# A change to a kernel

A Trainium2 kernel in raw Bass. Each change is traced through the code before it is run; then its result is given, and at the end why.

## The inputs

The reference program's inputs, by name, type and shape:

~~~text
x: float32 [32, 32, 512]
ctx_1024: float32 [32, 257, 512]
mask_1x1xSxS2_ik0: int32 [1, 1, 32, 257]
L0_xattn_Wq: float32 [512, 512]
L0_xattn_bq: float32 [512]
L0_xattn_Wk: float32 [512, 512]
L0_xattn_bk: float32 [512]
L0_xattn_Wv: float32 [512, 512]
L0_xattn_bv: float32 [512]
L0_xattn_Wo: float32 [512, 512]
L0_xattn_bo: float32 [512]
L0_attn_Wq: float32 [512, 512]
L0_attn_bq: float32 [512]
L0_attn_Wk: float32 [512, 512]
L0_attn_bk: float32 [512]
L0_attn_Wv: float32 [512, 512]
L0_attn_bv: float32 [512]
L0_ffn_W1: float32 [8, 512, 2048]
L0_ffn_W2: float32 [8, 2048, 512]
L0_ffn_Wg: float32 [512, 8]
L0_ffn_bg: float32 [8]
~~~

## The kernel

This version passes the check below. Parts that the changes do not touch are left out, as marked.

~~~python
from contextlib import ExitStack
from itertools import count
import concourse.bass as bass
from concourse import mybir
F32 = mybir.dt.float32
F16 = mybir.dt.float16
I32 = mybir.dt.int32
U32 = mybir.dt.uint32
ALU = mybir.AluOpType
ACT = mybir.ActivationFunctionType
AX_X = mybir.AxisListType.X
P = 128
B, S, D = 32, 32, 512
L = 257
H = 16
DK = D // H
KC = D // P
HC = P // DK
T = B * S
NT = T // P
# ... lines 21 to 35 left out
NF = D // 2
HT = NT // 2
# ... lines 38 to 48 left out
def perceiver_block(nc, i, out):
    ctx = ExitStack()
    with ctx:
        def sem(name):
            return ctx.enter_context(nc.semaphore(name))
        KB = 1024
        arena = ctx.enter_context(nc.sbuf_tensor("arena", [P, 204 * KB // 4], F32))
        banks = [ctx.enter_context(nc.psum_tensor(f"bank{n}", [P, 512], F32)) for n in range(8)]
        BA, BB, BC, BD, BE, BF, BG, BH = banks
        PROJ_BANKS = (BA, BB, BE)
        SCORE_BANKS = (BC, BD, BF, BH)
        HALF = P // 2
        TR_BANKS = (BF, BG, BH, BE)
        FIRST_PROJ = (BA, BB, BE, BC, BD, BA, BB, BC)
        Q_BANKS = (BA, BB, BA, BB, BA, BB, BA, BG)
        FOLD_BANKS = (BC, BA, BD, BB)
        H_BANKS = (BA, BB, BE, BF)
        FIRST_BANKS = (BG, BH, BA, BB)
        def size(shape, dt):
            n = 2 if dt == F16 else 4
            for x in shape:
                n *= x
            return n
        def view(off, shape, dt, parts=P):
            n = size(shape, dt)
            assert off % 4 == 0 and n % 4 == 0 and off + n <= 204 * KB, (off, n)
            a = arena[0:parts, off // 4:(off + n) // 4]
            if dt != F32:
                a = a.bitcast(dt)
            if len(shape) > 1:
                names = [f"d{k}" for k in range(len(shape))]
                a = a.rearrange(f"p ({' '.join(names)}) -> p {' '.join(names)}",
                                **{k: v for k, v in zip(names, shape)})
            return a
        class Region:
            def __init__(self, start, end):
                self.at, self.end = start, end
            def take(self, shape, dt, parts=P):
                v = view(self.at, shape, dt, parts)
                self.at += -(-size(shape, dt) // 32) * 32
                assert self.at <= self.end, (self.at, self.end)
                return v
        keep = Region(0, 28 * KB)
        x_tok = keep.take([NT, D], F32)
        ident = keep.take([P], F32)
# ... lines 94 to 100 stand in the diff
        minus_half = keep.take([NT], F32)
        shift = keep.take([NT], F32)
        rstd = keep.take([NT], F32)
        score_sums = keep.take([PAIRS], F32)
        sums_scaled = keep.take([PAIRS], F32)
        recip = keep.take([PAIRS], F32)
        row_max = keep.take([PAIRS], F32)
        neg_max = keep.take([PAIRS], F32)
        diag = keep.take([PAIRS], F32, parts=LAST_ROWS)
        own_head = keep.take([2], F32)
        dft_bias = keep.take([KC, 4], F32)
        lhs_bind = keep.take([3, 2, B], F32)
        bind_sums = keep.take([4, 2, B], F32)
        perm = keep.take([NT, CAP], F16)
        slot_iota = keep.take([CAP], F32)
        tri16 = keep.take([P], F16)
        ones16 = keep.take([P], F16)
        wg_stage = keep.take([KC, E], F32)
        wg_hl = [keep.take([KC, E], F16) for _ in range(2)]
        bg_bc = keep.take([E], F32)
        rank_order = keep.take([E], F32)
        tok_ids = keep.take([NT, 2], F16)
        own_ids = keep.take([NT, E, 2], F16)
        own_rank = keep.take([NT], F32)
        id_offset = keep.take([2], F32)
        logits, is_max, score, slot_of = (keep.take([NT, E], F32) for _ in range(4))
        onehot16 = keep.take([NT, E], F16)
        top, top2 = (keep.take([NT], F32) for _ in range(2))
        most = keep.take([1], F32)
        more_rounds = keep.take([1], I32)
        ids = [keep.take([E, 2], I32), keep.take([E, 2], I32, parts=CB)]
        quarter_ids = keep.take([E, 2], I32)
        quarter_offset = keep.take([2], F32)
        ab_stage = keep.take([2, 2, 4], F32)
        ab_sd = keep.take([2, 2, 4], F32)
        ab = [keep.take([2, 2, 4], F16) for _ in range(2)]
        xa = Region(28 * KB, 204 * KB)
        q_off = xa.at
        qT = [xa.take([KC, T], F16) for _ in range(2)]
        wk_off = xa.at
        wk = [xa.take([KC, D], F16) for _ in range(2)]
        wv = [xa.take([KC, D], F16) for _ in range(2)]
        wo_off = xa.at
        wo = [xa.take([KC, D], F16) for _ in range(2)]
        attT = [xa.take([KC, T], F16) for _ in range(2)]
        lnT = attT
        stage_off = xa.at
        ctx_stage = [xa.take([KC, PB * LM], F32) for _ in range(2)]
        ctx_all = xa.take([4, KC, PB * LM], F16)
        ctx_hl = [[ctx_all[:, 2 * n + z] for z in range(2)] for n in range(2)]
        kT_off = xa.at
        kT = [xa.take([KC, PB, L + 1], F16) for _ in range(2)]
        v_hl = [xa.take([PB * 2, D], F16) for _ in range(2)]
        q_bd = [xa.take([KC, PB, HALF], F16) for _ in range(2)]
        sm_off = xa.at
        sm = xa.take([PAIRS, L], F32)
        p_off = xa.at
        p_rows = [xa.take([P_BLOCKS * P], F16) for _ in range(PB)]
        p_hl = [[z[:, n * KC * LM:(n + 1) * KC * LM].rearrange("p (c x) -> p c x", c=KC) for z in p_rows] for n in range(2)]
        p_last = [z[:, 2 * KC * LM:2 * KC * LM + LAST_ROWS].rearrange("p (r n j) -> p r n j", r=2, n=2) for z in p_rows]
        pt_off = xa.at
        pT = [xa.take([P_BLOCKS, P], F16) for _ in range(PB)]
        p_last_f = xa.take([PAIRS], F32)
        vl_all = xa.take([STEPS, P], F16, parts=LAST_ROWS)
        vl_cur = xa.take([PAIRS, P], F16)
        att_st = [xa.take([KC, PB, 2, S], F16) for _ in range(2)]
        klast = [xa.take([KC, B], F16) for _ in range(2)]
        ctxl_stage = xa.take([KC, B], F32)
        ctxl = [xa.take([KC, B], F16) for _ in range(2)]
        bk_col = xa.take([KC], F32)
# ... lines 171 to 176 stand in the diff
        vlast = [view(sm_off + 2 * KB + n * 256, [P], F16) for n in range(2)]
        bv_stage = view(sm_off + 2 * KB + 512, [KC, P], F32)
        W_HALF = 4 * KB
        wt_off = 204 * KB - 7 * W_HALF
        assert wt_off >= xa.at
        a_at = [wt_off + (1 + 2 * n) * W_HALF for n in range(3)]
        wt_stage = [view(a, [KC, D], F32) for a in a_at]
        wt_a = [view(a, [2, D], F32) for a in a_at]
        wt_b = [view(a + W_HALF, [2, D], F32) for a in a_at]
        wt_sum = view(wt_off, [2, D], F32)
        wt = [[[view(base + n * W_HALF // 2, [2, D], F16) for n in range(2)] for base in (a_at[k] + W_HALF, a_at[k])]
              for k in range(3)]
        xhat0 = view(wt_off, [NT, D], F32)
        wk_stage, wv_stage = ctx_stage[1], wt_stage[2]
        wq = [view(a_at[2] + n * W_HALF, [KC, D], F16) for n in range(2)]
        wq_stage = view(p_off, [KC, D], F32)
        wo_stage = wt_sum
        xhat1 = view(q_off, [NT, D], F32)
        ln1T = [[view(wk_off + (half * 2 + n) * 4 * KB, [KC, D], F16) for n in range(2)] for half in range(2)]
        fa = Region(stage_off, 204 * KB)
        dft_off = fa.at
        dft = [fa.take([2, 2, NF], F16) for _ in range(2)]
        idft = fa.take([KC, NF], F32)
        wf_off = fa.at
        wf = [[fa.take([KC, D], F16) for _ in range(2)] for _ in range(3)]
        assert fa.at <= kT_off
        spec_off = fa.at
        spec = [[fa.take([KC, D], F32) for _ in range(2)] for _ in range(3)]
        after_spec = fa.at
        prod = view(dft_off, [2, D], F32)
        PW = KC * 512
        PIECE = 8 * KB
        e_stage = ([view((172 + 8 * n) * KB, [PW], F32) for n in range(4)]
                   + [view(q_off + n * PIECE, [PW], F32) for n in range(4)])
        assert q_off + 4 * PIECE <= wo_off
        def is_first(n):
            return isinstance(n, int) and n == 0
        def piece_stage(n, k):
            return k % 4 if is_first(n) else k
        def piece_landed(n, k):
# ... lines 217 to 236 left out
        ctx_landed0 ctx_landed1 dft_landed idft_landed wt_landed0 wt_landed1 wt_landed2 ab_landed out_landed
# ... lines 238 to 242 left out
        products unbound irfft_ps x2_done chain_dve chain_pool pool_waits
# ... lines 244 to 253 left out
        def from_zero(count):
            return max(count, 0) if isinstance(count, int) else count
# ... lines 256 to 263 left out
        def _(sp):
# ... lines 265 to 268 left out
            sp.dma_start(x_tok[:, 0:2], i["x_t"][:, 0:2]).then_inc(s["x_landed0"], 16)
            sp.dma_start(x_tok[:, 2:HT], i["x_t"][:, 2:HT]).then_inc(s["x_landed1"], 16)
# ... lines 271 to 278 left out
            sp.dma_start(x_tok[:, HT:NT], i["x_t"][:, HT:NT]).then_inc(s["x_landed2"], 16)
# ... lines 280 to 292 left out
            for rows, n in ((0, 0), (PAIRS, 0), (2 * PAIRS, 1), (3 * PAIRS, 1)):
                sp.dma_start(vl_all[rows:rows + PAIRS],
                             i["vlast_dram"][n].rearrange("(t b) (c x) -> (b c) t x", b=PB, c=KC)
                             ).then_inc(s["vl_landed"], 16)
            def load_mixing(n):
                sp.dma_start(wt_stage[n], i["awt"][n].rearrange("p k c d -> p (k c) d")).then_inc(s[f"wt_landed{n}"], 16)
            sp.wait_ge(s["tr_ps"], NT)
            load_mixing(0)
            load_mixing(1)
            def p_transposed(m):
                for b in range(PB):
                    if m == 0 and b == 1:
                        sp.wait_ge(s["q_lo"], 2 * KC)
                    sp.wait_ge(s["p_lo"], m * 8 + (4 + 4 * b))
                    sp.wait_ge(s["p_last_ready"], m * 2 + (1 + b))
                    if m > 0:
                        sp.wait_ge(s["pv_ps"], m * 2 - 1 + b)
                    sp.dma_start_transpose(pT[b], p_rows[b]).then_inc(s[f"pt_landed{b}"], 16)
            def load_ctx(st, par):
                sp.wait_ge(s["split_lo"], st - 1)
                sp.dma_start(ctx_stage[par], i["ctx_t"][st]).then_inc(s[f"ctx_landed{par}"], 16)
            for m in range(STEPS):
                p_transposed(m)
                if m + 3 < STEPS:
                    load_ctx(m + 3, (m + 1) % 2)
                if m == 1:
                    sp.wait_ge(s["q_ps"], 2 * KC)
                    load_mixing(2)
                    for src, dst in ((i["slot_iota"], slot_iota), (i["tri16"], tri16), (i["ones16"], ones16),
                                     (i["wg"], wg_stage), (i["bg"].partition_broadcast(P), bg_bc),
                                     (i["rank_order"], rank_order), (i["tok_ids"], tok_ids),
                                     (i["id_offset"], id_offset), (i["quarter_offset"], quarter_offset)):
                        sp.dma_start(dst, src).then_inc(s["gate_landed"], 16)
                if m in OUT_STEPS:
                    n = OUT_STEPS.index(m)
                    sp.wait_ge(s["w_lo"], 2 + n)
                    sp.wait_ge(s["wt_lo"], 6)
                    sp.dma_start(wo_stage, i["wo_t"][:, 2 * n:2 * n + 2]).then_inc(s[f"wo_landed{n}"], 16)
                if m + 3 == STEPS:
                    sp.wait_ge(s["split_lo"], STEPS)
                    for n in range(2):
                        sp.dma_start(dft[n], i["dft16"][n]).then_inc(s["dft_landed"], 16)
# ... lines 335 to 340 stand in the diff
                sp.dma_start(e_stage[at], src[bass.ds(e * 4 + k % 4, 1)].rearrange("a p x -> p (a x)")
                             ).then_inc(s[f"e_landed{at}"], 16)
            sp.wait_ge(s["fold_ps"], 3 * KC)
            sp.wait_ge(s["pv_free"], STEPS * PB)
            for k in range(PIECES - 1):
                sp.wait_ge(s["e_lo"], from_zero(k - 3))
                load_piece(0, 0, k)
            l2_rows = i["l2_dram"].rearrange("(h t p) (n d) -> h n p t d", h=2, p=P, n=2)
            for half in range(2):
                sp.wait_ge(s["l2_lo"], half * HT + HT)
                for n in range(2):
                    sp.dma_start(l2_rows[half, n], l2_hl[half][n]).then_inc(s["l2_stored"], 16)
            sp.wait_ge(s["e_lo"], PIECES - 4)
            load_piece(0, 0, PIECES - 1)
            sp.wait_ge(s["x2_done"], NT)
            sp.dma_start(i["x2_dram"].rearrange("(t p) d -> p t d", p=P), x_tok).then_inc(s["x2_stored"], 16)
            for k in range(PIECES):
                if k < 4:
                    sp.wait_ge(s["e_lo"], k + 5)
                if k == 4:
                    sp.wait_ge(s["l2_stored"], 64)
                    sp.wait_ge(s["xs_done"], 2)
                load_piece(1, 1, k)
            def expert_pieces(n, e):
                for k in range(PIECES):
                    sp.wait_ge(s["e_lo"], n * PIECES + (k - 7))
                    load_piece(n, e, k)
            with sp.Fori(2, E) as e:
                expert_pieces(e, e)
            sp.wait_ge(s["routed"], 1)
            with sp.If(sp.value_load(more_rounds[0:1, 0:1], min_val=0, max_val=1) > 0):
                with sp.Fori(1, ROUNDS) as r:
                    with sp.Fori(0, E) as e:
                        expert_pieces(r * E + e, e)
        @block.gpsimd
        def _(pool):
            g = nc.gpsimd
            def power(n):
# ... lines 379 to 399 left out
            def last_keys(m, b):
# ... lines 401 to 406 left out
                both = p_last_f[:, js].unsqueeze(1).broadcast_to((P, 2, KC))
# ... lines 408 to 412 left out
            def queries_of(st):
# ... lines 414 to 416 left out
                for n in range(2):
# ... lines 418 to 420 left out
                    for b in range(PB):
                        g.tensor_tensor(q_bd[n][:, :, b, :].rearrange("p c (r q) -> p c r q", r=2),
                                        qT[n][:, :, bass.ds(st * (PB * S) + b * S, S)].unsqueeze(2)
                                        .broadcast_to((P, KC, 2, S)),
                                        own_head.unsqueeze(1).unsqueeze(3).broadcast_to((P, KC, 2, S)), ALU.mult)
                    last = g.tensor_copy(kT[n][:, :, :, LM], klast[n][:, :, bass.ds(st * PB, PB)])
                last.then_inc(s["q_ready"], 1)
            def last_values(m):
# ... lines 429 to 433 left out
                g.tensor_tensor(vl_cur[0:LAST_ROWS],
                                vl_all[:, bass.ds(m, 1), :].broadcast_to((LAST_ROWS, PAIRS, P)),
                                diag.unsqueeze(2).broadcast_to((LAST_ROWS, PAIRS, P)), ALU.mult
# ... lines 437 to 488 left out
            pool.wait_ge(s["unbound"], 4)
# ... lines 490 to 544 left out
        def _(act):
# ... lines 546 to 563 left out
            def query(n):
                act.wait_ge(s["q_ps"], n + 1)
                act.wait_ge(s["q_lo"], from_zero(n - 1))
# ... lines 567 to 579 left out
            def first_step():
# ... lines 581 to 600 left out
                for rows in (B, 2 * B):
                    hi(vl_cur[rows:rows + 1].rearrange("p (b c) x -> p b c x", b=PB),
                       bv_stage[rows:rows + 1].unsqueeze(1).broadcast_to((1, PB, KC, P)), SX).then_inc(s["bv_hi"], 1)
# ... lines 604 to 635 left out
            def step(st, par, landed, cur=True, nxt=True, mixing=None):
# ... lines 637 to 670 left out
                if cur:
                    act.wait_ge(s["att_copied"], from_zero(st * (2 * HC) - 2 * HC))
# ... lines 673 to 708 left out
            for n, (m, c, half) in enumerate(SPEC_ORDER):
# ... lines 710 to 712 left out
                a.activation(spec[m][half][:, c, :], (BC, BD)[n % 2][:], ACT.Identity,
# ... lines 714 to 722 left out
            act.wait_ge(s["unbound"], 2)
# ... lines 724 to 726 left out
            for t in LN_GROUPS[5]:
                a.activation(l2_f[:, t, :], x_tok[:, t, :], ACT.Identity, bias=shift[:, t:t + 1],
                             scale=rstd[:, t:t + 1]).then_inc(s["l2_normal"], 1)
                l2_split(t)
            act.wait_ge(s["unbound"], 4)
# ... lines 732 to 739 left out
            def expert(n, prev=True, nxt=True):
                for k in range(FC // 2):
                    act.wait_ge(s["h_ps"], n * 8 + k + 1)
                    act.wait_ge(s["h_lo"], from_zero(n * 8 + k - 3))
# ... lines 744 to 774 left out
        def _(dve):
# ... lines 776 to 779 left out
            def variances(ts, scale=1.0):
                for t in ts:
                    last = v.bn_aggr(mean_var[:, t, :], stats[:, t, :])
                last.then_inc(s["chain_dve"], 1)
                dve.wait_ge(s["chain_dve"], next(chain))
                v.tensor_scalar(var_eps[:, ts[0]:ts[-1] + 1], mean_var[:, ts[0]:ts[-1] + 1, 1], EPS, scale, ALU.add,
                                ALU.mult).then_inc(s["ln_var"], 1)
            def normalise(n, dst):
                dve.wait_ge(s["ln_rstd"], n + 1)
                for t in LN_GROUPS[n]:
                    v.tensor_scalar(dst[:, t, :], x_tok[:, t, :], mean_var[:, t, 0:1], rstd[:, t:t + 1],
# ... lines 791 to 799 left out
            def token_stats(half):
                for t in LN_GROUPS[half]:
                    dve.wait_ge(s[f"x_landed{min(t // 2, 2)}"], 16)
                    last = v.bn_stats(stats[:, t, :], x_tok[:, t, :])
# ... lines 804 to 818 left out
            def scores(st, j):
                bank = SCORE_BANKS[j % 4]
                dve.wait_ge(s["s_ps"], st * PAIRS + j + 1)
                v.scalar_tensor_tensor(sm[:, j, :], bank[:, 0:L], bank[:, L:L + 1], mask_bias,
                                       ALU.add, ALU.add).then_inc(s["s_free"], 1)
# ... lines 824 to 843 left out
            def first_step():
                v.memset(fill, 1.0).then_inc(s["fill_ready"], 1)
# ... lines 846 to 859 left out
                k_bias = [kT[n][:, :, :, L] for n in range(2)]
                bk_all = bk_col.unsqueeze(2).broadcast_to((P, KC, PB))
# ... lines 862 to 865 left out
                v.tensor_scalar(mask_bias, mask_int, 0.0, NEG, ALU.is_equal, ALU.mult)
# ... lines 867 to 876 left out
                v.tensor_tensor(ab_sd[:, 0], ab_stage[:, 0], ab_stage[:, 1], ALU.add)
# ... lines 878 to 884 left out
                rows = slice(2 * B, 2 * B + 1)
                own = vl_cur[rows].rearrange("p (b c) x -> p b c x", b=PB)
                lo(own, bv_stage[rows].unsqueeze(1).broadcast_to((1, PB, KC, P)), SX, own).then_inc(s["bv_lo"], 1)
# ... lines 888 to 913 left out
            def add_bias(n):
                dve.wait_ge(s["bias_landed"], 16)
                v.tensor_tensor(x_tok[:, n], x_tok[:, n], bias_tile, ALU.add).then_inc(s["x_biased"], 1)
            def weight_sums(k):
                dve.wait_ge(s[f"wt_landed{k}"], 16)
                v.tensor_tensor(wt_sum, wt_a[k], wt_b[k], ALU.add).then_inc(s["wt_sums"], 1)
                dve.wait_ge(s["wt_sums"], 2 * k + 1)
                v.tensor_tensor(wt_b[k], wt_a[k], wt_b[k], ALU.subtract).then_inc(s["wt_sums"], 1)
            def weight_half_sums(k):
                dve.wait_ge(s["wt_sums"], 2 * k + 2)
                for n, (dst, z) in enumerate(((wt_a[k], wt_sum), (wt_sum, wt_b[k]))):
                    if n:
                        dve.wait_ge(s["wt_halves"], 2 * k + 1)
                    v.tensor_tensor(dst[:, 0], z[:, 0], z[:, 1], ALU.add)
# ... lines 928 to 1003 left out
            def x1(t):
                dve.wait_ge(s["wo_ps"], t + 1)
                v.scalar_tensor_tensor(x_tok[:, t, :], (BE, BF, BA, BB)[t % 4][:], 1.0 / (SX * SW), x_tok[:, t, :],
                                       ALU.mult, ALU.add).then_inc(s["x1_done"], 1)
                dve.wait_ge(s["x1_done"], t + 1)
                return v.bn_stats(stats[:, t, :], x_tok[:, t, :])
# ... lines 1010 to 1030 left out
            def bind(half, parity):
                bs = slice(half * (B // 2), (half + 1) * (B // 2))
                k_, v_ = (spec[m][half][:, 2 * parity:2 * parity + 2] for m in (1, 2))
                by_batch = prod.rearrange("p r (b q) -> p r b q", q=S)
                done = BIND_PRODUCTS[half][parity]
                dve.wait_ge(s["spec_done"], BIND_SPECTRA[half][parity])
                v.tensor_tensor(prod, k_, v_, ALU.mult).then_inc(s["products"], 1)
                dve.wait_ge(s["products"], done + 1)
                v.reduce_sum(bind_sums[:, 0:2, parity, bs], by_batch, AX_X).then_inc(s["products"], 1)
                dve.wait_ge(s["products"], done + 2)
                v.tensor_tensor(prod[:, 0], k_[:, 0], v_[:, 1], ALU.mult)
                v.tensor_tensor(prod[:, 1], k_[:, 1], v_[:, 0], ALU.mult).then_inc(s["products"], 1)
                dve.wait_ge(s["products"], done + 3)
                v.reduce_sum(bind_sums[:, 2:4, parity, bs], by_batch, AX_X).then_inc(s["products"], 1)
                dve.wait_ge(s["products"], done + 4)
                at = (slice(None), parity, bs)
                v.tensor_tensor(a1[at], rr[at], ii[at], ALU.subtract)
                v.tensor_tensor(a2[at], ri[at], ir[at], ALU.add)
                last = v.tensor_tensor(b2[at], ii[at], rr[at], ALU.subtract)
                if parity == 0:
                    last.then_inc(s["chain_dve"], 1)
                    dve.wait_ge(s["chain_dve"], next(chain))
                    at = (slice(0, 1), 0, bs)
                    v.tensor_copy(a1[at], rr[at])
                    v.tensor_copy(b2[at], ii[at])
                    last = v.memset(a2[at], 0.0)
                last.then_inc(s["chain_dve"], 1)
                dve.wait_ge(s["chain_dve"], next(chain))
            def unbind(half, parity):
                bs = slice(half * (B // 2), (half + 1) * (B // 2))
                def over_tokens(z):
                    return z[:, parity, bs].unsqueeze(2).broadcast_to((P, B // 2, S))
                def part(m, r):
                    return spec[m][half][:, 2 * parity + r].rearrange("p (b q) -> p b q", q=S)
                n = half * 2 + parity
                dve.wait_ge(s["spec_done"], UNBIND_SPECTRA[half][parity])
                for r, (c0, c1) in enumerate(((a1, a2), (a2, b2))):
                    v.tensor_tensor(part(1, r), part(0, 0), over_tokens(c0), ALU.mult)
                    v.tensor_tensor(prod[:, r].rearrange("p (b q) -> p b q", q=S), part(0, 1), over_tokens(c1), ALU.mult
                                    ).then_inc(s["products"], 1)
                for r in range(2):
                    dve.wait_ge(s["products"], UNBIND_PRODUCTS[half][parity] + 1 + r)
                    last = v.tensor_tensor(part(1, r), part(1, r), prod[:, r].rearrange("p (b q) -> p b q", q=S), ALU.add)
                last.then_inc(s["unbound"], 1)
# ... lines 1075 to 1080 stand in the diff
                v.tensor_tensor(both, both, even.unsqueeze(1).broadcast_to((P, 2, NF)), ALU.add
                                ).then_inc(s["chain_dve"], 1)
                dve.wait_ge(s["chain_dve"], next(chain))
                v.tensor_tensor(both[:, 0], both[:, 0], odd, ALU.add)
                v.tensor_tensor(both[:, 1], both[:, 1], odd, ALU.subtract).then_inc(s["x2_done"], 1)
                dve.wait_ge(s["x2_done"], t + 1)
                return v.bn_stats(stats[:, t, :], x_tok[:, t, :])
            def l2_lo(t):
                dve.wait_ge(s["l2_hi"], t + 1)
                v.tensor_tensor(l2_tile(1, t), l2_f[:, t, :], l2_tile(0, t), ALU.subtract).then_inc(s["l2_lo"], 1)
            piece_lo(0, 0)
            bind(0, 0)
            tokens_lo(ln1T_tile, NT, range(HT, NT))
            unbind(0, 0)
            piece_lo(0, 1)
            bind(0, 1)
            unbind(0, 1)
            piece_lo(0, 2)
            bind(1, 0)
            for t in range(HT):
                last = x2(t)
            last.then_inc(s["chain_dve"], 1)
            dve.wait_ge(s["chain_dve"], next(chain))
            variances(LN_GROUPS[4], SX ** -2)
            dve.wait_ge(s["wg_split"], 1)
            lo(wg_hl[1], wg_stage, SG, wg_hl[0]).then_inc(s["wg_split"], 1)
            normalise(4, l2_f)
            bind(1, 1)
            unbind(1, 0)
            unbind(1, 1)
            for n, (t, u) in ((5, LN_GROUPS[5]), (6, LN_GROUPS[6])):
                x2(t)
                x2(u).then_inc(s["chain_dve"], 1)
                dve.wait_ge(s["chain_dve"], next(chain))
                variances((t, u), SX ** -2)
                if n == 5:
                    dve.wait_ge(s["ln_rstd"], n + 1)
                    v.scalar_tensor_tensor(shift[:, t:u + 1], mean_var[:, t:u + 1, 0], -1.0, rstd[:, t:u + 1],
                                           ALU.mult, ALU.mult).then_inc(s["l2_shift"], 1)
# ... lines 1120 to 1124 left out
            def by_tile(z):
                return z.unsqueeze(1).broadcast_to((P, NT, E))
            def by_expert(z):
                return z.unsqueeze(2).broadcast_to((P, NT, E))
            dve.wait_ge(s["logits_ps"], 1)
            v.scalar_tensor_tensor(
                logits, BC[:, 0:NT * E].rearrange("p (t e) -> p t e", e=E), 1.0 / (SX * SG), by_tile(bg_bc),
                ALU.mult, ALU.add).then_inc(s["chain_dve"], 1)
# ... lines 1133 to 1143 left out
            v.tensor_tensor(own_ids, onehot16.unsqueeze(3).broadcast_to((P, NT, E, 2)),
                            tok_ids.unsqueeze(2).broadcast_to((P, NT, E, 2)), ALU.mult).then_inc(s["own_done"], 1)
            dve.wait_ge(s["rank_ps"], 1)
            v.scalar_tensor_tensor(slot_of, BD[:, 0:NT * E].rearrange("p (t e) -> p t e", e=E), 1.0, onehot16,
                                   ALU.add, ALU.mult).then_inc(s["chain_dve"], 1)
# ... lines 1149 to 1151 left out
            def slots(rank):
                for half in range(2):
                    ts = slice(half * HT, (half + 1) * HT)
                    v.tensor_tensor(perm[:, ts], slot_iota.unsqueeze(1).broadcast_to((P, HT, CAP)),
                                    rank[:, ts].unsqueeze(2).broadcast_to((P, HT, CAP)), ALU.is_equal
# ... lines 1157 to 1167 left out
            def take_ids(r):
                dve.wait_ge(s["ids_ps"], r + 1)
                v.tensor_tensor(ids[0], BH[:, 0:2 * E].rearrange("p (e n) -> p e n", n=2),
                                id_offset.unsqueeze(1).broadcast_to((P, E, 2)), ALU.add)
                v.tensor_tensor(ids[1], BH[0:CB, 2 * E:4 * E].rearrange("p (e n) -> p e n", n=2),
                                id_offset[0:CB].unsqueeze(1).broadcast_to((CB, E, 2)), ALU.add)
                v.scalar_tensor_tensor(quarter_ids, BH[:, 2 * E:4 * E].rearrange("p (e n) -> p e n", n=2), float(KC),
                                       quarter_offset.unsqueeze(1).broadcast_to((P, E, 2)), ALU.mult, ALU.add
                                       ).then_inc(s["ids_done"], 1)
            def rows_out(n):
                dve.wait_ge(s["rows_landed"], n * 32 + 32)
                dve.wait_ge(s["y_main"], n + 1)
                v.scalar_tensor_tensor(y_rows[0], BC[:], 1.0 / (S2 * SH), x2_rows[0], ALU.mult, ALU.add
                                       ).then_inc(s["y_head"], 1)
                dve.wait_ge(s["y_ps"], n * 2 + 2)
                v.scalar_tensor_tensor(y_rows[1], BD[:, 0:P], 1.0 / (S2 * SH), x2_rows[1], ALU.mult, ALU.add
# ... lines 1184 to 1207 left out
            def round_(r, first):
                if first:
                    slots(slot_of[:, :, 0])
                    dve.wait_ge(s["count_ps"], 1)
                    v.reduce_max(most, BE[:, 0:E], AX_X).then_inc(s["chain_dve"], 1)
# ... lines 1213 to 1234 left out
            with dve.If(dve.value_load(more_rounds[0:1, 0:1], min_val=0, max_val=1) > 0):
                with dve.Fori(1, ROUNDS) as r:
                    v.tensor_scalar(own_rank, own_rank, -float(CAP), None, ALU.add).then_inc(s["ranks_moved"], 1)
# ... lines 1238 to 1241 left out
        def _(pe):
            m = nc.tensor
            def product(out_ap, pairs):
                pairs = list(pairs)
                for n, (w, x) in enumerate(pairs):
# ... lines 1247 to 1250 left out
            def transpose_tokens(base, src, half):
                for t in range(half * HT, (half + 1) * HT):
                    pe.wait_ge(s["ln_out"], base + t + 1)
                    pe.wait_ge(s["tr_free"], from_zero(base + t - 3))
# ... lines 1255 to 1257 left out
            def queries(ns):
                for n in ns:
                    half, c = divmod(n, KC)
                    pe.wait_ge(s["q_f32"], from_zero(n - 1))
# ... lines 1262 to 1287 left out
            for _ in range(FILLERS):
                m.matmul(BH[:], fill[:, 0:P], fill[:, P:], start=True, stop=True)
# ... lines 1290 to 1328 left out
            def fold(n):
# ... lines 1330 to 1334 left out
                pe.wait_ge(s["fold_free"], from_zero(n - 3))
                cos_even, cos_odd = NF // 2 + 1, NF // 2
                for parity, part, cols in ((0, 0, slice(0, cos_even)), (0, 1, slice(cos_even, NF)),
                                           (1, 1, slice(0, cos_odd)), (1, 0, slice(cos_odd, NF))):
                    w = [u[:, part, c * P:(c + 1) * P] for u in wt[mm][parity]]
                    pairs = [(u, z[:, parity, cols]) for u, z in hl_passes(w, half_dft)]
                    if parity == 0 and part == 0:
                        pairs += [(u[:, 1, c * P:(c + 1) * P], mid_row[:, 0:cos_even]) for u in wt[mm][0]]
                    last = product(FOLD_BANKS[n % 4][:, parity * NF + cols.start:parity * NF + cols.stop], pairs)
# ... lines 1344 to 1348 left out
            def scores(st, b):
                for c in range(0, KC, 2):
                    pe.wait_ge(s["s_free"], from_zero(st * PAIRS + b * KC + c - 2))
                    pe.sem_inc(s["pe_waits"], 1)
                    tiles = [(c + odd, r, (r + odd) % 2) for odd in range(2) for r in range(2)]
                    for n, (u, z) in enumerate(hl_passes(q_bd, kT)):
                        for cc, r, at in tiles:
                            rows = slice(r * HALF, (r + 1) * HALF)
                            last = m.matmul(SCORE_BANKS[cc][at * HALF:(at + 1) * HALF, 0:L + 1], u[rows, cc, b, :],
                                            z[rows, cc, b, :], start=(n == 0), stop=(n == 2))
                    last.then_inc(s["s_ps"], 2)
            def step(st, cur=True):
# ... lines 1361 to 1363 left out
                def k_proj(c):
                    if cur:
                        pe.wait_ge(s["proj_free"], from_zero(n0 + (-1, 0, -2, 1)[c]))
# ... lines 1367 to 1376 left out
                def attention(b):
                    for c in range(KC):
# ... lines 1379 to 1382 left out
                        for n, (w, x) in enumerate(pairs):
# ... lines 1384 to 1399 left out
                pe.wait_ge(s["pv_free"], from_zero(st * 2 - 2))
# ... lines 1401 to 1421 left out
                step(st)
            pe.wait_ge(s["wt_lo"], 6)
            pe.wait_ge(s["w_lo"], 4)
            pe.wait_ge(s["dft_landed"], 80)
            step(STEPS, cur=False)
            def bias_spectra():
                pe.wait_ge(s["ab_split"], 3)
                pe.wait_ge(s["pv_free"], STEPS * PB)
                for c in range(KC):
                    parity, part = divmod(c, 2)
                    last = product(BG[:, c * 4:(c + 1) * 4],
                                   [(z[:, parity, k, part * P:(part + 1) * P], u[:, parity, k, :]) for k in range(2)
                                    for u, z in hl_passes(ab, dft)])
                last.then_inc(s["abias_ps"], 1)
            for t in range(NT):
                pe.wait_ge(s["att_copied"], (2 * t + 2) * (2 * HC))
                pe.wait_ge(s["x1_done"], from_zero(t - 3))
                if t == 2:
                    bias_spectra()
                    pe.wait_ge(s["fold_free"], 3 * KC)
                split_product((BE, BF, BA, BB)[t % 4][:], attT, wo,
                              lambda k: (slice(None), k, slice(t * P, (t + 1) * P)),
                              lambda k: (slice(None), k, slice(None))).then_inc(s["wo_ps"], 1)
                if t == NT - 2:
                    pe.wait_ge(s["abias_done"], 1)
                    pe.wait_ge(s["x1_done"], HT + 2)
                    transpose_tokens(NT, xhat1, 0)
            pe.wait_ge(s["x1_done"], NT)
            pe.wait_ge(s["tr_free"], NT + HT)
            def spectra(ns):
                for n in ns:
                    mm, c, half = SPEC_ORDER[n]
                    pe.wait_ge(s["spec_done"], from_zero(n - 1))
                    split_product((BC, BD)[n % 2][:], wf[mm], ln1T[half],
                                  lambda k: (slice(None), k, slice(c * P, (c + 1) * P)),
                                  lambda k: (slice(None), k, slice(None))).then_inc(s["spec_ps"], 1)
            def back(t, parity):
                pe.wait_ge(s["x2_done"], from_zero(t - 3))
                pe.wait_ge(s["unbound"], 2 * (t // HT) + parity + 1)
# ... lines 1461 to 1466 stand in the diff
                bank = (BG, BH)[t % 2][:].bitcast(F16)
                for n in range(2):
                    for c in range(KC):
                        slot = n * KC + c
                        last = m.transpose(bank[:, slot * P:(slot + 1) * P], l2_tile(n, t)[:, c * P:(c + 1) * P], ident16)
                last.then_inc(s["lt_ps"], 1)
            def gate(t):
                pe.wait_ge(s["lt_done"], t + 1)
                return product(BC[:, t * E:(t + 1) * E],
                               [(l2T[:, t, u, c, :], wg_hl[z][:, c, :]) for c in range(KC)
                                for u, z in ((0, 0), (0, 1), (1, 0))])
            spectra(range(6))
            transpose_tokens(NT, xhat1, 1)
# ... lines 1480 to 1495 stand in the diff
            pe.wait_ge(s["spec_done"], 24)
            for t in range(HT):
                gate(t)
            gate_transpose(HT)
            gate_transpose(HT + 1)
            gate_transpose(HT + 2)
            gate(HT)
            gate_transpose(HT + 3)
            for t in range(HT + 1, NT):
                last = gate(t)
            last.then_inc(s["logits_ps"], 1)
            pe.wait_ge(s["onehot_done"], 1)
            m.matmul(BD[:, 0:NT * E], tri16, onehot16.rearrange("p t e -> p (t e)"), start=True, stop=False)
            for k in range(NT - 1):
                last = m.matmul(BD[:, (k + 1) * E:NT * E].rearrange("p (t e) -> p t e", e=E), ones16,
                                onehot16[:, k:k + 1, :].broadcast_to((P, NT - 1 - k, E)), start=False, stop=(k == NT - 2))
            last.then_inc(s["rank_ps"], 1)
            product(BE[:, 0:E], [(ones16, onehot16[:, k, :]) for k in range(NT)]).then_inc(s["count_ps"], 1)
            def first_gather():
                pe.wait_ge(s["perm_done"], 2)
                for c in range(KC):
                    for z in range(2):
                        last = product(FIRST_BANKS[c][:, z * CAP:(z + 1) * CAP],
                                       [(l2_tile(z, t)[:, c * P:(c + 1) * P], perm[:, t, :]) for t in range(NT)])
                    last.then_inc(s["first_ps"], 1)
            def slot_ids(r):
                pe.wait_ge(s["own_done"], 1)
                pe.wait_ge(s["perm_done"], 2 * r + 4)
                product(BH[:, 0:2 * E], [(perm[:, t, 0:P], own_ids[:, t].rearrange("p e n -> p (e n)"))
                                         for t in range(NT)])
                for j in range(KC):
                    last = product(BH[j * CB:(j + 1) * CB, 2 * E:4 * E],
                                   [(perm[:, t, P:CAP], own_ids[:, t].rearrange("p e n -> p (e n)")) for t in range(NT)])
                last.then_inc(s["ids_ps"], 1)
            def token_transposes(n):
                pe.wait_ge(s["x_rows_landed"], n * 32)
                for part, (lo_, hi_) in enumerate(((0, P), (P, CAP))):
                    for z in range(2):
                        bank = (BG, BH)[z][:].bitcast(F16)
                        for c in range(KC):
                            last = m.transpose(bank[:, c * CAP + lo_:c * CAP + hi_],
# ... lines 1537 to 1550 left out
            def expert(n, nxt=True, first=False):
                pe.wait_ge(s["xs_done"], n * 2 + 2)
                for k in range(FC // 2):
                    pe.wait_ge(s["e_lo"], n * 8 + k // 2 + 1)
                    pe.wait_ge(s["gelu_done"], from_zero(n * 8 + k - 3))
# ... lines 1556 to 1599 left out
SPEC_ORDER = ([(m, 2 * a + r, 0) for a in range(2) for m in (1, 2, 0) for r in range(2)]
              + [(m, 2 * a + r, 1) for ms in ((1, 2), (0,)) for a in range(2) for m in ms for r in range(2)])
BIND_SPECTRA = ((4, 10), (16, 20))
UNBIND_SPECTRA = ((6, 12), (22, 24))
BIND_PRODUCTS = ((0, 6), (12, 16))
UNBIND_PRODUCTS = ((4, 10), (20, 22))
EARLY_PIECES = (1, 7, 13, 19)
OUT_STEPS = (10, 12)
FILLERS = 11
LN_GROUPS = [range(HT), range(HT, NT)] * 2 + [range(HT), range(HT, HT + 2), range(HT + 2, NT)]
def host_constants():
    import numpy as np
    n = np.arange(D)
    f = np.concatenate([np.arange(0, NF, 2), np.arange(1, NF, 2)])
    ang = 2 * np.pi * ((n[:, None] * f[None, :]) % D) / D
    h = NF // 2
    fwd = np.concatenate([np.cos(ang)[:, :h], -np.sin(ang)[:, :h], np.cos(ang)[:, h:], -np.sin(ang)[:, h:]], 1)
    fwd[:, h] = np.where(n % 2, -1.0, 1.0)
    inv = fwd.T * (2.0 / D)
    inv[0] /= 2
    inv[h] /= 2
    fs = fwd[:NF] * SW
    hi = fs.astype(np.float16)
    dft16 = np.stack([hi, (fs - hi).astype(np.float16)])
    def chunks(a):
        return np.ascontiguousarray(a.reshape(KC, P, -1).swapaxes(0, 1))
    e, g = np.arange(P)[:, None], np.arange(h)[None, :]
    even, odd = 2 * np.pi * ((2 * e * np.arange(h + 1)) % D) / D, 2 * np.pi * ((e * (2 * g + 1)) % D) / D
    half = np.stack([np.concatenate([np.cos(even), -np.sin(even[:, 1:h])], 1),
                     np.concatenate([np.cos(odd), -np.sin(odd)], 1)], 1)
    half[0, 0, :h + 1] = (np.arange(h + 1) + 1) % 2
    half[0, 1, h:] = -np.sin(2 * np.pi * ((h * (2 * g[0] + 1)) % D) / D)
    half *= SW
    half_hi = half.astype(np.float16)
    mid_row = np.zeros((P, h + 2), np.float16)
    mid_row[0, :h + 1] = SW * (np.arange(h + 1) % 2)
    return {
        "half_dft16": np.stack([half_hi, (half - half_hi).astype(np.float16)]),
# ... lines 1638 to 1643 stand in the diff
        "slot_iota": np.tile(np.arange(1, CAP + 1, dtype=np.float32), (P, 1)),
        "tri16": np.triu(np.ones((P, P), np.float16), 1),
        "ones16": np.ones((P, P), np.float16),
        "rank_order": np.tile(np.arange(E, 0, -1, dtype=np.float32), (P, 1)),
        "tok_ids": np.stack([np.arange(T), np.arange(T) - 2 * T], 1).reshape(NT, P, 2).swapaxes(0, 1).astype(np.float16),
        "id_offset": np.tile(np.array([0, 2 * T], np.float32), (P, 1)),
        "quarter_offset": np.stack([np.arange(P) // CB, np.arange(P) // CB + 2 * T * KC], 1).astype(np.float32),
        "diag": np.tile(np.eye(PAIRS, dtype=np.float32), (LAST_ROWS // PAIRS, 1)),
    }
def lay_out(x, ctx_1024, mask_1x1xSxS2_ik0, L0_xattn_Wq, L0_xattn_bq, L0_xattn_Wk, L0_xattn_bk, L0_xattn_Wv,
            L0_xattn_bv, L0_xattn_Wo, L0_xattn_bo, L0_attn_Wq, L0_attn_bq, L0_attn_Wk, L0_attn_bk, L0_attn_Wv,
            L0_attn_bv, L0_ffn_W1, L0_ffn_W2, L0_ffn_Wg, L0_ffn_bg):
    import numpy as np
    a = np.asarray
    def chunks(w):
        return np.ascontiguousarray(a(w).reshape(KC, P, -1).swapaxes(0, 1))
    def mirrored(w):
        e = np.arange(P)
        rows = np.stack([e, np.where(e, 2 * P - e, P)], 1)
        return np.ascontiguousarray(np.stack([w[rows], w[rows + 2 * P]], 1))
    def column(b):
        return np.ascontiguousarray(a(b).reshape(KC, P).T)
    c = a(ctx_1024)
    main = c[:, :LM].reshape(STEPS, PB, LM, KC, P).transpose(0, 4, 3, 1, 2).reshape(STEPS, P, KC, PB * LM)
    last = c[:, LM].reshape(B, KC, P).transpose(2, 1, 0)
    zero = np.zeros_like(a(L0_attn_bq))
    return {
        "x_t": np.ascontiguousarray(a(x).reshape(NT, P, D).swapaxes(0, 1)),
        "ctx_t": np.ascontiguousarray(main), "ctx_last": np.ascontiguousarray(last),
        "mask": np.ascontiguousarray(a(mask_1x1xSxS2_ik0).reshape(S, L)),
        "wq_t": chunks(a(L0_xattn_Wq).T), "wk_t": chunks(a(L0_xattn_Wk).T), "wv_t": chunks(a(L0_xattn_Wv).T),
        "wo_t": chunks(a(L0_xattn_Wo).T),
        "bq": column(L0_xattn_bq), "bk": column(L0_xattn_bk), "bv": a(L0_xattn_bv).reshape(1, KC, P), "bo": a(L0_xattn_bo),
        "awt": np.stack([mirrored(a(w).T) for w in (L0_attn_Wq, L0_attn_Wk, L0_attn_Wv)]),
        "wg": chunks(L0_ffn_Wg), "bg": a(L0_ffn_bg),
        "w1": np.ascontiguousarray(a(L0_ffn_W1).reshape(E, KC, P, 4, 512).transpose(0, 3, 2, 1, 4)).reshape(E * 4, P, -1),
        "w2": np.ascontiguousarray(a(L0_ffn_W2).reshape(E, KC, KC, P, D).transpose(0, 1, 3, 2, 4)).reshape(E * 4, P, -1),
        "ab": chunks(np.stack([a(L0_attn_bq), a(L0_attn_bk), a(L0_attn_bv), zero], 1)).reshape(P, 2, 2, 4),
# ... lines 1682 to 1697 left out
~~~

## The check

Each version is built for the chip and then run in the instruction-level simulator with its race detector on. The run must end, and the outputs must be finite and agree with the reference within bounds. A version can fail by a data race, a semaphore race, a deadlock, NaN or inf, wrong values, a read of memory that it has not written, or a refusal by the build. The simulator fills memory that was never written with NaN and refuses most reads of bytes that still belong to an earlier tile.

## Change 1, to the kernel above

~~~diff
--- before.py
+++ after.py
@@ -94,7 +94,7 @@
         ident16 = keep.take([P], F16)
         bq_col = keep.take([KC], F32)
         bq_scaled = keep.take([KC], F32)
-        mask_bias = keep.take([L], F32)
+        idft_minus = keep.take([2, NF], F32)
         stats = keep.take([NT, 6], F32)
         mean_var = keep.take([NT, 2], F32)
         var_eps = keep.take([NT], F32)
@@ -171,6 +171,7 @@
         bias_tile = xa.take([D], F32)
         half_dft = [xa.take([2, NF], F16) for _ in range(2)]
         mid_row = xa.take([NF // 2 + 2], F16)
+        mask_bias = xa.take([L], F32)
         fill = xa.take([P + D], F16)
         mask_int = view(sm_off, [L], I32)
         q_f = [view(pt_off + P_BLOCKS * P * 2 + n * 2 * KB, [D], F32) for n in range(2)]
@@ -335,6 +336,7 @@
                         sp.dma_start(half_dft[n], i["half_dft16"][n]).then_inc(s["dft_landed"], 16)
                     sp.dma_start(mid_row, i["mid_row"]).then_inc(s["dft_landed"], 16)
                     sp.dma_start(idft, i["idft"]).then_inc(s["idft_landed"], 16)
+                    sp.dma_start(idft_minus, i["idft_minus"]).then_inc(s["idft_landed"], 16)
             def load_piece(n, e, k):
                 src = i["w1"] if k < 4 else i["w2"]
                 at = piece_stage(n, k)
@@ -1075,6 +1077,11 @@
                 dve.wait_ge(s["unbound"], n + 1)
             def x2(t):
                 bank = (BA, BB, BE, BF)[t % 4]
+                if t >= HT:
+                    dve.wait_ge(s["irfft_ps"], t + 1)
+                    v.tensor_tensor(x_tok[:, t, :], x_tok[:, t, :], bank[:], ALU.add).then_inc(s["x2_done"], 1)
+                    dve.wait_ge(s["x2_done"], t + 1)
+                    return v.bn_stats(stats[:, t, :], x_tok[:, t, :])
                 even, odd = bank[:, 0:NF], bank[:, NF:D]
                 both = x_tok[:, t, :].rearrange("p (h n) -> p h n", h=2)
                 dve.wait_ge(s["irfft_ps"], t + 1)
@@ -1461,6 +1468,19 @@
                 return product((BA, BB, BE, BF)[t % 4][:, parity * NF:(parity + 1) * NF],
                                [(spec[1][t // HT][:, c, t % HT * P:(t % HT + 1) * P], idft[:, c, :])
                                 for c in (2 * parity, 2 * parity + 1)])
+            def back_both(t, parity):
+                pe.wait_ge(s["x2_done"], from_zero(t - 3))
+                pe.wait_ge(s["unbound"], 2 + parity + 1)
+                for c in (2 * parity, 2 * parity + 1):
+                    w = spec[1][1][:, c, t % HT * P:(t % HT + 1) * P]
+                    bank = (BA, BB, BE, BF)[t % 4]
+                    if parity == 0:
+                        last = m.matmul(bank[:].rearrange("p (h n) -> p h n", h=2), w,
+                                        idft[:, c:c + 1, :].broadcast_to((P, 2, NF)), start=(c == 0), stop=False)
+                    else:
+                        for h, rows in enumerate((idft[:, c, :], idft_minus[:, c - 2, :])):
+                            last = m.matmul(bank[:, h * NF:(h + 1) * NF], w, rows, start=False, stop=(c == KC - 1 and h == 1))
+                return last
             def gate_transpose(t):
                 pe.wait_ge(s["l2_lo"], t + 1)
                 pe.wait_ge(s["lt_done"], from_zero(t - 1))
@@ -1480,16 +1500,16 @@
             spectra(range(6, 12))
             pe.wait_ge(s["tr_free"], 2 * NT)
             spectra(range(12, 16))
-            pe.wait_ge(s["idft_landed"], 16)
+            pe.wait_ge(s["idft_landed"], 32)
             for t in range(HT):
                 for parity in range(2):
                     last = back(t, parity)
                 last.then_inc(s["irfft_ps"], 1)
             spectra(range(16, 24))
             for t in range(HT, NT):
-                back(t, 0)
+                back_both(t, 0)
             for t in range(HT, NT):
-                back(t, 1).then_inc(s["irfft_ps"], 1)
+                back_both(t, 1).then_inc(s["irfft_ps"], 1)
             for t in range(HT):
                 gate_transpose(t)
             pe.wait_ge(s["wg_split"], 2)
@@ -1638,6 +1658,7 @@
         "mid_row": mid_row,
         "dft16": np.ascontiguousarray(dft16.reshape(2, 2, P, 2, NF).transpose(0, 2, 3, 1, 4)),
         "idft": chunks(inv[:, :NF].astype(np.float32)),
+        "idft_minus": np.ascontiguousarray(chunks(-inv[:, :NF].astype(np.float32))[:, 2:]),
         "ident": np.eye(P, dtype=np.float32),
         "ident16": np.eye(P, dtype=np.float16),
         "own_head": np.tile(np.repeat(np.eye(2, dtype=np.float32), DK, 0), (2, 1)),
~~~

### Trace

1. Hunks in order.
- `mask_bias` [257] F32 leaves `keep`; `idft_minus` [2, 256] F32 takes its place there.
- `mask_bias` is taken from `xa`, between `mid_row` and `fill`, so `fill` moves up.
- SP gains a DMA into `idft_minus`, counted on `idft_landed`.
- `x2` gains a branch for t >= 4: one add of a whole bank.
- PE gains `back_both` on BA, BB, BE, BF, reading `spec[1][1]`, `idft` and `idft_minus`.
- The `idft_landed` wait goes from 16 to 32, and the second half's loops call `back_both`.
- The host adds `idft_minus`.

2. Does `keep` still fit in 28 KB = 28672? The constants are partly unprinted. PB is 2 (KC*PB = PAIRS = 8, STEPS 16), CB 32, CAP 160 and E probably 8.
- `x_tok` 16384, idents 768, two bq columns 64: 17216. `idft_minus` 2048: 19264.
- Statistics 384, then `diag` and the five pair vectors 192, `own_head` 32, `dft_bias` 64: 19936.
- `lhs_bind` 768 and `bind_sums` 1024: 21728. `perm` 2560, `slot_iota` 640, tri and ones 512: 25440.
- Gate arrays and ids through `own_ids`: 128+128+32+32+32+256 = 608, giving 26048. `own_rank` and `id_offset` 64, four logit arrays 1024, onehot 128, small ones 128: 27392.
- `ids` 128, `quarter_ids` 64, offset 32, ab 64+64+64: 27808.
With those constants 864 bytes remain.

3. Does `xa` still end at or below `wt_off`? `wt_off` = 208896 - 28672 = 180224.
- Start 28672. qT 16384: 45056. wk, wv, wo 24576: 69632. attT 16384: 86016. ctx_stage 16384: 102400. ctx_all 16384: 118784.
- kT 8256: 127040. v_hl 8192: 135232. q_bd 2048: 137280. sm 8224: 145504.
- A p row needs 2*4*256 + 32 = 2080 columns, so 17 blocks. p_rows 8704: 154208. pT 8704: 162912.
- p_last_f 32, vl_all 4096, vl_cur 2048, att_st 2048: 171136. klast, ctxl_stage, ctxl 1536: 172672. bk_col 32: 172704.
- bias_tile 2048: 174752. half_dft 2048: 176800. mid_row 288: 177088. mask_bias 1056: 178144. fill 1280: 179424.
`assert wt_offset >= xa.at` is really `assert wt_off >= xa.at`, and it holds by 800 bytes. The bytes of `mask_bias` are 177088 to 178144.

4. Who else writes 177088..178144 while `mask_bias` lives? It is written in DVE's `first_step` and read by every `scores` through the last step. The weight views start at 180224. The `fa` region's specs end at 118784 + 49152 = 167936. `e_stage[0]` starts at 172 KB = 176128 and covers it. Could that DMA land during attention? SP waits `fold_ps` 12 and `pv_free` STEPS*PB = 32 first. The last P*V product needs `pT`, which needs `p_lo`, which comes from `sm`, which the last `scores` wrote. So the last read precedes the load. Left-out lines 217 to 236 hold further views, and nothing can be said about them.

5. Is `idft_minus` filled before PE reads it? SP issues it at m = 13 into 17216..19264 of `keep`, a range that no printed view overlays. Both idft DMAs add 16, and PE waits `idft_landed` 32, which is the full total. No partial count of one DMA can stand in for the other. `chunks(...)[:, 2:]` has shape [128, 2, 256], matching the destination.

6. Is the arithmetic right? `inv` rows in chunks 0 and 1 are even frequencies, the Nyquist row at h included. At position n + 256 these repeat. Chunks 2 and 3 are odd frequencies and change sign. `back_both(t, 0)` writes c = 0, 1 into both halves. `back_both(t, 1)` adds `idft[:, c]` to half 0 and `idft_minus[:, c - 2]` to half 1, indices 0 and 1. The bank holds even+odd and even-odd, what the old `x2` built with its add and subtract. No scale is lost, since the old branch applied none either.

7. Do the written bits hold across the split? For t = 4, bank BA: c = 0 has start=True and covers all 512 columns, clearing and then setting the bits. c = 1 adds. Then t = 5, 6, 7 start in BB, BE, BF; a start clears only its own bank, as the Trainium skill's PSUM page says. Then t = 4 with parity 1 runs start=False in two halves, adding onto set bits. No other PE write goes to BA in between. Half 0 never gets stop=True. That page says `last_mm` has no observable effect, and the rank product also stops on a part of its columns only.

8. Are the operands legal? The moving operand is [128, 2, 256] F32 with a zero step, 512 columns, the tensor-engine page's limit. The output is exactly one 2 KiB bank. The weights are F32 like the moving data. The new DVE add has one PSUM input, `bank[:]`, and one SBUF input, and writes SBUF in place at equal addresses.

9. Bank reuse: `back_both(4, 0)` waits `x2_done` 1, so x2(0) has finished with BA; t = 7 waits 4, so x2(3) has finished with BF. Parity 1 waits on the same values. `unbound` is awaited at 3 and 4, and `unbind(1, 0)` is the third increment. DVE performs x2(0..3) before those unbinds, and PE issues back(0..3) before spectra 16 to 23. No cycle forms.

10. Semaphore counts in the new branch: `irfft_ps` reaches t + 1 through the last matmul of `back_both(t, 1)`. PE matmuls complete in program order, so every write to that bank is finished. DVE then reads BA while PE may write BB, a different bank. `x2_done` rises once per tile, so SP's wait for 8 is met. The removed `chain_dve` increment sits with its own `next(chain)`, and both are skipped together. The wait on `x2_done` t + 1 stands between the add and `bn_stats`, closing the same-engine read after write.

11. Overwrites of operands: `prod` covers 86016..90112, the dft area; `idft` begins at 90112. `spec[1][1]` is read until the same `irfft_ps` events as before.

12. Weighing: no fault found. The riskiest new access is `mask_bias` beneath `e_stage[0]`, closed by `sp.wait_ge(s["pv_free"], STEPS * PB)`. The 800-byte margin and unprinted views are the remaining doubt. The forecast is that the version should pass.

Verdict before the run: it passes the check (chance of passing: 88 in 100).

### Result

The version passed the check. It also gave the right result on a Trainium2 chip.

## Why change 1 passed

A near version failed with a data race:

~~~text
RaceCondition: Single-core race (core 0)
READ(arena) without proper synchronization with prior op WRITE(arena) that updates e_landed0 to 32, but this READ only waited on e_landed0 >= 16. The prior op is SDMA packets on HWDGE queue of SP (qSPDynamicHW) engines 0,1,2,3,4,5,6,7,8,9,10,11,12,13,14,15 (#112 on engine 0).
Prior Instruction I-290 :  SP DMACopy wait:S[e_lo]>=1 out=[dt.float32@arena_set+44032:[[52224, 128], [1, 2048]]] in=[dt.float32@in_w2_set:[[2048, 128], [1, 2048]]] queue=qSPDynamicHW mode=Copy oob_is_err=True cce_op=AluOpType.bypass single_packet=False ant_dge_precooked=True  update:S[e_landed0]+=16
[cut]
~~~

From that version to this one:

~~~diff
--- before.py
+++ after.py
@@ -95,5 +95,5 @@
         bq_col = keep.take([KC], F32)
         bq_scaled = keep.take([KC], F32)
-        mask_bias = keep.take([L], F32)
+        idft_minus = keep.take([2, NF], F32)
         stats = keep.take([NT, 6], F32)
         mean_var = keep.take([NT, 2], F32)
@@ -132,5 +132,4 @@
         quarter_ids = keep.take([E, 2], I32)
         quarter_offset = keep.take([2], F32)
-        fill = keep.take([P + D], F16)
         ab_stage = keep.take([2, 2, 4], F32)
         ab_sd = keep.take([2, 2, 4], F32)
@@ -173,5 +172,6 @@
         half_dft = [xa.take([2, NF], F16) for _ in range(2)]
         mid_row = xa.take([NF // 2 + 2], F16)
-        idft_minus = xa.take([2, NF], F32)
+        mask_bias = xa.take([L], F32)
+        fill = xa.take([P + D], F16)
         mask_int = view(sm_off, [L], I32)
         q_f = [view(pt_off + P_BLOCKS * P * 2 + n * 2 * KB, [D], F32) for n in range(2)]
@@ -1480,5 +1480,5 @@
                     else:
                         for h, rows in enumerate((idft[:, c, :], idft_minus[:, c - 2, :])):
-                            last = m.matmul(bank[:, h * NF:(h + 1) * NF], w, rows, start=False, stop=(c == KC - 1))
+                            last = m.matmul(bank[:, h * NF:(h + 1) * NF], w, rows, start=False, stop=(c == KC - 1 and h == 1))
                 return last
             def gate_transpose(t):
~~~

The version holds because `idft_minus` has bytes of its own until the last `back_both(t, 1)`. `idft_minus = keep.take([2, NF], F32)` puts it in `keep`, which ends at 28 KB. The expert stages start at `q_off` (28 KB) and at 172 KB, so no printed view covers it.

The near version used `idft_minus = xa.take([2, NF], F32)` after `mid_row`. By recount that is bytes 177088 to 179136, inside `e_stage[0]` (176128 to 184320). The message's write goes to `arena_set+44032`, which is 176128 bytes. It comes from `in_w2_set`, waits `e_lo` >= 1 and takes `e_landed0` to 32, which is piece 4 of expert 0. The read is not named; it is likely the matmul reading `idft_minus[:, c - 2, :]`. Piece 0 goes into the same stage earlier, so ordering piece 4 alone would likely still leave weights there (not run).

What the swap puts under `e_stage[0]` instead is `mask_bias`, last read by the final `scores`, and `fill`, whose only printed reads are the filler matmuls ahead of the attention steps. SP waits `sp.wait_ge(s["pv_free"], STEPS * PB)` before the first piece, and the last P·V product depends on those scores. The rule comes from the code and the message: a shared region needs its last read ordered before the next write. The result also came out right on the chip.

The trace in hindsight. The forecast was right. Step 5 decided it, by finding no printed view over `idft_minus` in `keep`; step 4 closed the other half, `mask_bias` under `e_stage[0]`. Step 12 ranks only the `mask_bias` side as riskiest, while the near version failed where step 5 looked. The sums recount: 27808 of 28672 bytes in `keep`, and 179424 against 180224 in `xa`. They rest on inferred constants such as CAP 160 and E 8. The pass settles that both regions fit, that the unprinted views caused no fault the check reports, and that the check accepts half 0 of the bank without its own `stop=True`.

To carry over. When a new constant is placed in a reused arena, compare its last read with the first later load whose stage covers its bytes. If a buffer is swapped to make room, do the same for the buffer that moved.
